# A change to a kernel

A Trainium2 kernel in raw Bass. Each change is traced through the code before it is run; then its result is given, and at the end why.

## The inputs

From the reference program:

~~~python
kernel_name = 'mk_hybrid_d1_jaxref_r8_6f90a3'
~~~

The reference program's inputs, by name, type and shape:

~~~text
L0_attn_a_x: float32 [4, 1024, 128]
L0_attn_a_w_attn: float32 [256, 128]
L0_attn_a_b_attn: float32 [256]
L0_attn_a_w_k2: float32 [128, 128]
L0_attn_a_b_k2: float32 [128]
L0_attn_a_w_proj: float32 [128, 128]
L0_attn_a_b_proj: float32 [128]
L0_attn_b_W_in: float32 [128, 512]
L0_attn_b_conv_w: float32 [256, 1, 4]
L0_attn_b_conv_b: float32 [256]
L0_attn_b_W_x: float32 [256, 96]
L0_attn_b_W_dt: float32 [64, 256]
L0_attn_b_b_dt: float32 [256]
L0_attn_b_A_log: float32 [256, 16]
L0_attn_b_D: float32 [256]
L0_attn_b_W_out: float32 [256, 128]
L0_ffn_sw1: float32 [128, 256]
L0_ffn_sw2: float32 [128, 256]
L0_ffn_sw3: float32 [256, 128]
L0_ffn_ew1: float32 [8, 128, 256]
L0_ffn_ew2: float32 [8, 128, 256]
L0_ffn_ew3: float32 [8, 256, 128]
L0_ffn_rw: float32 [128, 8]
L0_ffn_rb: float32 [8]
~~~

## The kernel

This version passes the check below. Parts that the changes do not touch are left out, as marked.

~~~python
from contextlib import ExitStack
import concourse.bass as bass
from concourse import mybir
ALU = mybir.AluOpType
ACT = mybir.ActivationFunctionType
AX = mybir.AxisListType
F32 = mybir.dt.float32
BF16 = mybir.dt.bfloat16
I32 = mybir.dt.int32
P = 128
B, T, D = 4, 1024, 128
N = B * T
HEADS, HD = 16, 8
GH = 4
GPB = HEADS // GH
GROUPS = B * GPB
BLK = T // P
# ... lines 18 to 27 left out
class Mem:
    def __init__(self, nc, ctx, stage):
        self.nc, self.ctx, self.stage, self.sems = nc, ctx, stage, []
    def sb(self, name, shape, dt=F32):
        return self.ctx.enter_context(self.nc.sbuf_tensor(f"{self.stage}_{name}", shape, dt))
    def ps(self, name, shape, dt=F32):
        return self.ctx.enter_context(self.nc.psum_tensor(f"{self.stage}_{name}", shape, dt))
    def sem(self, name):
        self.sems.append(self.ctx.enter_context(self.nc.semaphore(f"{self.stage}_{name}")))
# ... lines 37 to 78 left out
def now(v):
    return v.turns.at(v.a, v.b) if isinstance(v, Linear) else v
def constants(nc, m, dram):
# ... lines 82 to 90 left out
    with nc.Block() as block:
        @block.gpsimd
        def _(pool):
# ... lines 94 to 107 left out
            heads = c["same_head"][:].rearrange("p (g h d) -> p g h d", g=GPB, d=HD)
            for d in range(HD):
                nc.gpsimd.affine_select(out=heads, in_=heads, compare_op=ALU.not_equal, fill=1.0, base=-GH * d,
# ... lines 111 to 118 left out
def project(nc, dram, c, a):
    with ExitStack() as ctx:
# ... lines 121 to 150 left out
        def unit_of(t, i, k):
            at = ds(i * T + k * UNIT, UNIT) if not isinstance(i, int) else slice(i * T + k * UNIT, i * T + (k + 1) * UNIT)
# ... lines 153 to 155 left out
        with nc.Block() as block:
# ... lines 157 to 273 left out
            def _(act):
# ... lines 275 to 292 left out
                def second_part(i, k):
                    act.wait_ge(rest1[k], i + 1)
                    nc.scalar.activation(parts[k][:, :, 1, :], r[k][:], ACT.Copy).then_inc(part2[k], 1)
                    act.wait_ge(qa_ready[k], i + 1)
                    act.wait_ge(ka_ready[k], i + 1)
                    act.dma_start(dram["fT"][:, :, (ds(i * T + k * UNIT, UNIT) if not isinstance(i, int) else slice(i * T + k * UNIT, i * T + (k + 1) * UNIT))].rearrange("q p t -> p q t"),
                                  f[k][:, 2:4, :]).then_inc(f_stored[k], 16)
                turned(0, 0)
                features(0, 0)
                with act.Fori(0, B - 1) as i:
                    for k in range(2):
                        turned(*ahead(i, k))
                        features(*ahead(i, k))
                        second_part(i, k)
                turned(B - 1, 1)
                features(B - 1, 1)
                for k in range(2):
                    second_part(B - 1, k)
                for k in range(2):
                    act.wait_ge(f_stored[k], B * 16)
            @block.gpsimd
            def _(pool):
                for k in range(2):
                    nc.gpsimd.memset(vp[k][:], 1.0).then_inc(ones_ready, 1)
                nc.gpsimd.memset(power[:], -0.5).then_inc(ones_ready, 1)
                pool.wait_ge(ones_ready, 3)
                def rstd_of(i, k):
                    pool.wait_ge(mean[k], i * UPT + UPT)
                    if not isinstance(i, int) or i + k:
                        pool.wait_ge(rstd_ready[1 - k], i + k)
                    pool.wait_ge(xn_ready[k], i * UPT)
                    pool.sem_inc(passed, 1)
                    nc.gpsimd.tensor_scalar(veps[:], mv[k][:, :, 1], EPS, 1.0, ALU.add, ALU.mult).then_inc(veps_ready[k], 1)
                    pool.wait_ge(veps_ready[k], i + 1)
                    nc.gpsimd.tensor_tensor(rstd[k][:], veps[:], power[:], ALU.pow).then_inc(rstd_ready[k], 1)
                def split_last(i, k):
                    pool.wait_ge(part2[k], i + 1)
                    nc.gpsimd.tensor_tensor(parts[k][:, :, 2, :], r[k][:], parts[k][:, :, 1, :], ALU.subtract).then_inc(part3[k], 1)
                for k in range(2):
                    rstd_of(0, k)
                with pool.Fori(0, B - 1) as i:
                    for k in range(2):
                        rstd_of(i + 1, k)
                        split_last(i, k)
                for k in range(2):
                    split_last(B - 1, k)
        m.clear()
QW = 512
UNITS = [(0, j) for j in range(4)] + [(1, j) for j in range(8)]
UPG = len(UNITS)
STACKS = 4
RING = 4
SROWS = KROWS + PARTS
def rows_of(u):
    ch, j = UNITS[u]
    at = max(j * P, ch * QW)
    return at, (ch + 1) * QW - at
def on_diagonal(u):
    return rows_of(u)[0] == UNITS[u][1] * P
def steps_of(u):
    return [(u, (0, 1)), (u, (2, 3))] if rows_of(u)[1] > QW // 2 else [(u, (0, 1, 2, 3))]
STEPS = [s for u in range(UPG) for s in steps_of(u)]
SPG = len(STEPS)
ENDS = [max(n for n, s in enumerate(STEPS) if s[0] == u) for u in range(UPG)]
DIAGONALS = [u for u in range(UPG) if on_diagonal(u)]
DPG = len(DIAGONALS)
def row_tiles():
    out = []
    for half in range(2):
        for blk in range(BLK):
            w = min((blk + 1) * P - half * QW, QW)
            if w <= 0:
                continue
            per = QW // w if QW // w < 3 else GH
            out += [(blk, half, tuple(range(h, h + per)), w) for h in range(0, GH, per)]
    return out
ROWT = row_tiles()
NROW = len(ROWT)
TPG = NROW + 1
PV_LAG = 3
EARLY = 10
# ... lines 374 to 389 stand in the diff
        qs = [m.sb(f"qs{k}", [SROWS, GH, T], BF16) for k in range(STACKS)]
        ks = [m.sb(f"ks{k}", [SROWS, GH, T], BF16) for k in range(STACKS)]
        ones = m.sb("ones", [PARTS, GH * T], BF16)
        vc = [m.sb(f"vc{k}", [P, BLK, GH * (HD + 1)]) for k in range(2)]
        vw = [m.sb(f"vw{k}", [P, BLK, GH, 32]) for k in range(2)]
        nm = m.sb("nm", [P, GH, BLK])
        nm1 = m.sb("nm1", [P, GH, BLK // 2])
        nrest = m.sb("nrest", [P, GH * BLK])
        nparts = m.sb("nparts", [P, PARTS, GH * BLK], BF16)
        nrows = m.sb("nrows", [PARTS * GH * BLK, P], BF16)
        prob = [m.sb(f"prob{s}", [P, GH, QW]) for s in range(RING)]
        o = [m.sb(f"o{ch}", [P, QW]) for ch in range(2)]
        rec = [m.sb(f"rec{ch}", [P, UPT * GH]) for ch in range(2)]
        y = [m.sb(f"y{ch}", [P, UPT, GH, HD]) for ch in range(2)]
        ps_rows = [m.ps(f"ps_rows{s}", [P, QW]) for s in range(2)]
        ps_cols = [m.ps(f"ps_cols{s}", [P, 2, QW]) for s in range(2)]
        ps_o = [m.ps(f"ps_o{ch}", [P, QW]) for ch in range(2)]
        filled, passed, ones_ready, ones_stored = (m.sem(n) for n in ("filled", "passed", "ones_ready", "ones_st"))
        q_loaded, k_loaded = ([m.sem(f"{n}{k}") for k in range(STACKS)] for n in ("q_ld", "k_ld"))
        v_loaded, v_wide = m.pair("v_ld"), m.sem("v_wide")
        rows_done, rows_free = m.sem("rows_done"), m.sem("rows_free")
        joined, split_a, split_b, split_c, split_d = (m.sem(n) for n in ("joined", "split_a", "split_b", "split_c", "split_d"))
        max_stored = m.sem("max_st")
        cols_done, prob_done, masked, pv_done = (m.sem(n) for n in ("cols_done", "prob_done", "masked", "pv_done"))
        o_ready, turned, rec_ready, y_ready, y_stored = (m.pair(n) for n in ("o_ready", "turned", "rec", "y_ready", "y_st"))
        vp = dram["vp"].rearrange("(b j p) (g n) -> b g p j n", b=B, p=P, n=GH * (HD + 1))
        split = [dram["parts"][q * PARTS:(q + 1) * PARTS].rearrange("s b (g d h) t -> (b g) s d (h t)", g=GPB, h=GH) for q in range(2)]
        yar = dram["yar"].rearrange("g (c j p) n -> g c p j n", c=2, p=P)
        def load_stack(sp, g, k):
            for s in range(PARTS):
                at = s * PARTS * HD
                sp.dma_start(ks[k][at:at + PARTS * HD], split[1][g]).then_inc(k_loaded[k], 16)
                sp.dma_start(qs[k][at:at + PARTS * HD],
                             split[0][g, s].unsqueeze(0).broadcast_to([PARTS, HD, GH * T])).then_inc(q_loaded[k], 16)
        def store_max(sp, g, k):
            sp.wait_ge(rows_free, now(g * TPG + TPG))
            sp.dma_start(qs[k][KROWS:SROWS].rearrange("s h (j t) -> s (h j) t", t=P), nrows[:]).then_inc(max_stored, 16)
        def store_y(sp, g, at, ch):
            sp.wait_ge(y_ready[ch], now(g + 1))
            sp.sem_inc(passed, 1)
            sp.dma_start(yar[at, ch], y[ch][:].rearrange("p j h d -> p j (h d)")).then_inc(y_stored[ch], 16)
        def row_tile(g, k, n, loads):
            if n == 0:
                nc.tensor.wait_ge(q_loaded[k], now(loads * (PARTS * 16)))
                nc.tensor.wait_ge(k_loaded[k], now(loads * (PARTS * 16)))
            if not isinstance(g, int) or g * TPG + n >= 2:
                nc.tensor.wait_ge(rows_free, now(g * TPG + (n - 1)))
            blk, half, heads, w = ROWT[n]
            out = ps_rows[(k + n) % 2]
            plain = blk * P >= half * QW + w
            for x, h in enumerate(heads):
                done = nc.tensor.matmul(out[:, x * w:(x + 1) * w], qs[k][0:KROWS, h, blk * P:(blk + 1) * P],
                                        ks[k][0:KROWS, h, half * QW:half * QW + w], start=x == 0,
                                        stop=plain, skip_group_check=True)
            if not plain:
                for x, h in enumerate(heads):
                    done = nc.tensor.matmul(out[:, (x + 1) * w - P:(x + 1) * w], c["identb"][:], c["mask_rows"][:],
                                            start=False, stop=True, skip_group_check=True)
            done.then_inc(rows_done, 1)
        def turn_max(g, k):
            nc.tensor.wait_ge(split_d, now(g + 1))
            nc.tensor.wait_ge(rows_free, now(g * TPG + (NROW - 1)))
# ... lines 452 to 470 stand in the diff
            if u == 0:
                nc.tensor.wait_ge(v_wide, now(g + 1))
            if j == 0:
                nc.tensor.wait_ge(y_ready[ch], now(g * 1))
            if u in DIAGONALS:
                nc.tensor.wait_ge(masked, now(g * DPG + (DIAGONALS.index(u) + 1)))
            else:
                nc.tensor.wait_ge(prob_done, now(g * SPG + (ENDS[u] + 1)))
            last = (ch, j + 1) not in UNITS
            for h in range(GH):
                done = nc.tensor.matmul(ps_o[ch][32 * h:32 * h + 32, at - ch * QW:at - ch * QW + w], vw[k % 2][:, j, h, :],
                                        prob[u % RING][:, h, 0:w], start=j == 0, stop=last)
            done.then_inc(pv_done, 1)
        def turn_o(g, ch):
            nc.tensor.wait_ge(o_ready[ch], now(g + 1))
            for b in range(UPT):
                done = nc.tensor.transpose(ps_o[ch][:, b * P:(b + 1) * P], o[ch][:, b * P:(b + 1) * P], c["ident"][:])
            done.then_inc(turned[ch], 1)
        def max_tile(g, k, n):
            if n == 0:
                nc.vector.wait_ge(split_d, now(g * 1))
            nc.vector.wait_ge(rows_done, now(g * TPG + (n + 1)))
            blk, half, heads, w = ROWT[n]
            to = nm[:, heads[0]:heads[-1] + 1, blk] if half == 0 else nm1[:, heads[0]:heads[-1] + 1, blk - BLK // 2]
            nc.vector.tensor_reduce(to, ps_rows[(k + n) % 2][:, 0:len(heads) * w].rearrange("p (h w) -> p h w", w=w),
                                    AX.X, ALU.max, negate=True).then_inc(rows_free, 1)
        def split_max(dve, g):
            flat = nm[:].rearrange("p h j -> p (h j)")
            dve.wait_ge(rows_free, now(g * TPG + NROW))
            nc.vector.tensor_tensor(nm[:, :, BLK // 2:], nm[:, :, BLK // 2:], nm1[:], ALU.min).then_inc(joined, 1)
            dve.wait_ge(joined, now(g + 1))
            nc.vector.tensor_copy(nparts[:, 0, :], flat).then_inc(split_a, 1)
            dve.wait_ge(split_a, now(g + 1))
            nc.vector.tensor_tensor(nrest[:], flat, nparts[:, 0, :], ALU.subtract).then_inc(split_b, 1)
            dve.wait_ge(split_b, now(g + 1))
            nc.vector.tensor_copy(nparts[:, 1, :], nrest[:]).then_inc(split_c, 1)
            dve.wait_ge(split_c, now(g + 1))
            nc.vector.tensor_tensor(nparts[:, 2, :], nrest[:], nparts[:, 1, :], ALU.subtract).then_inc(split_d, 1)
        def keep_max(dve, g, k):
            dve.wait_ge(rows_done, now(g * TPG + TPG))
            dve.wait_ge(max_stored, now(g * 16))
            nc.vector.tensor_copy(nrows[:], turned_max(k)).then_inc(rows_free, 1)
        def divide(dve, g, ch):
            by_row = ps_o[ch][:].rearrange("p (n d) -> p n d", d=32)
            dve.wait_ge(turned[ch], now(g + 1))
            nc.vector.reciprocal(rec[ch][:], by_row[:, :, HD]).then_inc(rec_ready[ch], 1)
            dve.wait_ge(rec_ready[ch], now(g + 1))
            dve.wait_ge(y_stored[ch], now(g * 16))
            nc.vector.tensor_tensor(y[ch][:].rearrange("p j h d -> p (j h) d"), by_row[:, :, 0:HD],
                                    rec[ch][:].unsqueeze(2).broadcast_to([P, UPT * GH, HD]), ALU.mult).then_inc(y_ready[ch], 1)
        late = [u for u in range(UPG) if ENDS[u] + PV_LAG >= SPG]
# ... lines 522 to 538 stand in the diff
                    if prev and ENDS[u] + PV_LAG == s + SPG:
                        weighted(g - 1, (k - 1) % STACKS, u)
                if prev and s == turn_at[0]:
# ... lines 542 to 564 stand in the diff
                w = rows_of(u)[1]
                if heads[0] == 0 and (not isinstance(g, int) or g * UPG + u >= RING):
                    act.wait_ge(pv_done, now(g * UPG + (u - RING + 1)))
                act.wait_ge(cols_done, now(g * SPG + (s + 1)))
                nc.scalar.activation(prob[u % RING][:, heads[0]:heads[-1] + 1, 0:w],
                                     ps_cols[s % 2][:].rearrange("p b (x q) -> p (b x) q", x=len(heads) // 2)[:, :, 0:w],
                                     ACT.Exp).then_inc(prob_done, 1)
                if prev and s == keep_at[0]:
                    keep_o(act, g - 1, 1)
                if s == keep_at[1]:
                    keep_o(act, g, 0)
        def keep_o(act, g, ch):
            act.wait_ge(pv_done, now(g * UPG + (4 if ch == 0 else UPG)))
            act.wait_ge(turned[ch], now(g * 1))
            nc.scalar.activation(o[ch][:], ps_o[ch][:], ACT.Copy).then_inc(o_ready[ch], 1)
        def widen(pool, g, k, loads):
            pool.wait_ge(v_loaded[k % 2], now(loads * 16))
            if not isinstance(g, int) or g >= 2:
                pool.wait_ge(pv_done, now((g - 1) * UPG))
            pool.sem_inc(passed, 1)
            nc.gpsimd.tensor_copy(vw[k % 2][:, :, :, 0:HD + 1].rearrange("p j h n -> p (j h) n"),
                                  vc[k % 2][:].rearrange("p j (h n) -> p (j h) n", h=GH)).then_inc(v_wide, 1)
        def pool_group(pool, g, k, nxt, loads):
            for d, u in enumerate(DIAGONALS):
                pool.wait_ge(prob_done, now(g * SPG + (ENDS[u] + 1)))
                pool.sem_inc(passed, 1)
                nc.gpsimd.affine_select(out=prob[u % RING][:, :, 0:P], in_=prob[u % RING][:, :, 0:P], compare_op=ALU.is_ge, fill=0.0,
                                        base=0, pattern=[[0, GH], [1, P]], channel_multiplier=-1).then_inc(masked, 1)
                if nxt and d == DPG // 2 - 1:
                    widen(pool, g + 1, (k + 1) % STACKS, loads)
        def sp_group(sp, g, at, k, prev, nxt, stack, v):
            if stack:
                sp.wait_ge(cols_done, now(g * SPG))
                sp.sem_inc(passed, 1)
                load_stack(sp, at + 3, (k + 3) % STACKS)
            if v is not None:
                sp.wait_ge(v_wide, now(g + 1))
                sp.sem_inc(passed, 1)
                sp.dma_start(vc[k % 2][:], v).then_inc(v_loaded[k % 2], 16)
            if prev:
                store_y(sp, g - 1, at - 1, 1)
            store_y(sp, g, at, 0)
            if nxt:
                store_max(sp, g + 1, (k + 1) % STACKS)
        rounds = (GROUPS - 4) // 4
        with nc.Block() as block:
            @block.sync
            def _(sp):
                load_stack(sp, 0, 0)
                for k in range(2):
                    sp.dma_start(vc[k][:], vp[0, k]).then_inc(v_loaded[k], 16)
                load_stack(sp, 1, 1)
                sp.wait_ge(ones_ready, 1)
                for k in range(STACKS):
                    sp.dma_start(ks[k][KROWS:SROWS].rearrange("s h t -> s (h t)"), ones[:]).then_inc(ones_stored, 16)
                load_stack(sp, 2, 2)
                store_max(sp, 0, 0)
                sp_group(sp, 0, 0, 0, False, True, True, vp[0, 2])
                turns = Turns(sp, "attn_sp", ATTN_STRIDES)
                with sp.Fori(0, rounds) as turn:
                    for k in range(4):
                        g = Linear(turns, turn) * 4 + (k + 1)
                        sp_group(sp, g, turn * 4 + (k + 1), (k + 1) % 4, True, True, True,
                                 vp[turn + (k + 3) // 4, (k + 3) % 4])
                    turns.step()
                for g in range(GROUPS - 3, GROUPS):
                    last = g + 1 == GROUPS
                    sp_group(sp, g, g, g % 4, True, not last, False,
                             vp[(g + 2) // 4, (g + 2) % 4] if g + 2 < GROUPS else None)
                store_y(sp, GROUPS - 1, GROUPS - 1, 1)
                for ch in range(2):
                    sp.wait_ge(y_stored[ch], GROUPS * 16)
            @block.tensor
            def _(pe):
                for n in range(NROW):
                    row_tile(0, 0, n, 1)
                turn_max(0, 0)
                for n in range(EARLY):
                    row_tile(1, 1, n, 1)
                pe.wait_ge(ones_stored, STACKS * 16)
# ... lines 645 to 653 left out
                for u in late:
# ... lines 655 to 657 left out
            def _(dve):
                nc.vector.memset(ones[:], 1.0).then_inc(ones_ready, 1)
                for n in range(NROW):
                    max_tile(0, 0, n)
                split_max(dve, 0)
                keep_max(dve, 0, 0)
                for n in range(EARLY):
                    max_tile(1, 1, n)
# ... lines 666 to 703 left out
HALF = BLK // 2
MEM_STRIDES = sorted({1, 2, 7, 8, 16, 32, 64, 2 * PARTS * 16, 2 * PARTS * 16})
def memory(nc, dram, c, a):
    with ExitStack() as ctx:
# ... lines 708 to 750 left out
        def outputs(i, hg, b):
            t, half = hg * BLK + b, b // HALF
            out = ps_y[half][:, b % HALF, :]
            if b % HALF == 0:
                if hg:
                    nc.tensor.wait_ge(ym_ready, now(i * 8 + hg * 2 - 1 + half))
# ... lines 757 to 774 left out
        with nc.Block() as block:
# ... lines 776 to 798 left out
            def _(pe):
# ... lines 800 to 804 left out
                with pe.Fori(0, B) as turn:
# ... lines 806 to 826 left out
                    for half in range(2):
                        pe.wait_ge(ym_ready, now(i * 8 + 7 + half))
                        pe.wait_ge(x1_ready, now(i * 2 + half))
                        for b in range(half * HALF, (half + 1) * HALF):
# ... lines 831 to 837 left out
            def _(dve):
# ... lines 839 to 846 left out
                with dve.Fori(0, B) as turn:
# ... lines 848 to 861 left out
                    for half in range(2):
                        dve.wait_ge(p_done, now(i * 2 + half + 1))
                        dve.wait_ge(xb_ready, now(i * 1 + 1))
                        dve.wait_ge(x1_stored, now(i * 32 + half * 16))
                        nc.vector.tensor_tensor(x1[:, half * HALF:(half + 1) * HALF, :], ps_p[:], xb[:, half * HALF:(half + 1) * HALF, :],
# ... lines 867 to 869 left out
            def _(act):
                def batch(i, turn):
# ... lines 872 to 877 left out
                    if isinstance(i, int):
# ... lines 879 to 883 left out
                    for hg in range(GPB):
                        for half in range(2):
                            act.wait_ge(y_done, now(i * 32 + (hg * BLK + (half + 1) * HALF)))
                            nc.scalar.activation(ymT[:, hg, half * HALF * P:(half + 1) * HALF * P],
                                                 ps_y[half][:].rearrange("p j n -> p (j n)"), ACT.Copy).then_inc(ym_ready, 1)
                    for half in range(2):
                        at = turn * T + half * HALF * P
                        act.wait_ge(x1_ready, now(i * 2 + (half + 1)))
                        act.dma_start(dram["x1"][slice(at, at + HALF * P) if isinstance(at, int) else ds(at, HALF * P), :].rearrange("(j p) d -> p j d", p=P),
                                      x1[:, half * HALF:(half + 1) * HALF, :]).then_inc(x1_stored, 16)
# ... lines 894 to 907 left out
EXPERTS, HIDDEN, TOP = 8, 256, 2
# ... lines 909 to 921 left out
def unit_no(i, k):
    return slice(i * 2 + k, i * 2 + k + 1) if isinstance(i, int) else ds(i * 2 + k, 1)
def past(s, n):
    return not isinstance(s, int) or s >= n
# ... lines 926 to 937 left out
def route(nc, dram, c, a, stage, src, w, w_loaded, count, choice, t):
    with ExitStack() as ctx:
# ... lines 940 to 942 left out
        ones, before = m.sb("ones", [P, P], BF16), m.sb("before", [P, P], BF16)
# ... lines 944 to 978 left out
        def unit_of(t, i, k):
            at = ds(i * T + k * UNIT, UNIT) if not isinstance(i, int) else slice(i * T + k * UNIT, i * T + (k + 1) * UNIT)
# ... lines 981 to 1025 left out
        def place_dve(dve, i, k, turn):
# ... lines 1027 to 1043 left out
            nc.vector.tensor_copy(choice[:, slice(at, at + TOP * UPT) if isinstance(at, int) else ds(at, TOP * UPT)],
# ... lines 1045 to 1092 left out
        with nc.Block() as block:
            @block.sync
            def _(sp):
# ... lines 1096 to 1099 left out
                for h, n in enumerate(("sw1", "sw2")):
                    sp.dma_start(sw1[:, h, :], a[n]).then_inc(s_loaded, 16)
                sp.dma_start(sw3[:], a["sw3"].rearrange("(h p) n -> p h n", p=P)).then_inc(s_loaded, 16)
                for h, n in enumerate(("ew1", "ew2")):
# ... lines 1104 to 1260 left out
def table_memory(m):
# ... lines 1262 to 1267 left out
    total = m.sb("total", [P, 2 * B * TOP * UPT])
# ... lines 1269 to 1275 left out
    return {"tiles": tiles, "tilesi": tilesi, "ends": ends, "starts": starts, "onesv": onesv, "shift": shift, "jump": jump, "number": number, "total": total, "moved": moved, "result_row": result_row, "tile": tile, "enum": enum, "begun": begun, "over": over, "mine": mine, "local": local, "rows": rows, "eid": eid, "first": first, "at_expert": at_expert, "firsti": firsti}
def make_table(nc, dve, t, count, choice, step_dve, tabled):
    tiles, tilesi, ends, starts, onesv, shift = t["tiles"], t["tilesi"], t["ends"], t["starts"], t["onesv"], t["shift"]
    jump, number, total, moved, result_row, tile = t["jump"], t["number"], t["total"], t["moved"], t["result_row"], t["tile"]
    enum, begun, over, mine, local, rows = t["enum"], t["begun"], t["over"], t["mine"], t["local"], t["rows"]
    eid, first, at_expert, firsti = t["eid"], t["first"], t["at_expert"], t["firsti"]
    steps = 0
    def did(done):
        nonlocal steps
        steps += 1
        done.then_inc(step_dve, 1)
        dve.wait_ge(step_dve, steps)
# ... lines 1288 to 1311 left out
    for e in range(1, EXPERTS):
        did(nc.vector.tensor_scalar(moved[:], choice[:], float(e * REGION), jump[:, e:e + 1], ALU.is_ge, ALU.mult))
        last = choice if e == 1 else total
        did(nc.vector.tensor_tensor(total[:], last[:], moved[:], ALU.add))
    nc.vector.tensor_copy(result_row[:], total[:]).then_inc(tabled, 1)
def run_experts(nc, dram, c, stage, w, w_loaded, count, choice, t):
    with ExitStack() as ctx:
# ... lines 1319 to 1336 left out
        def number_of(i, q):
            return ds(i * AHEAD + q, 1) if not isinstance(i, int) else slice(i * AHEAD + q, i * AHEAD + q + 1)
        def rows_of(i, q):
            at = (i * AHEAD + q) * ROWS
            return slice(at, at + ROWS) if isinstance(i, int) else ds(at, ROWS)
# ... lines 1342 to 1354 left out
        with nc.Block() as block:
# ... lines 1356 to 1431 left out
            def _(act):
                turns = Turns(act, stage + "_act", EXPERT_STRIDES, first=1)
                def body(i, at, q, on):
                    s = i * AHEAD + q
                    if on[2]:
# ... lines 1437 to 1442 left out
                        act.dma_start(dram["ey"][rows_of(ti, tq), :].rearrange("(j p) d -> p j d", p=P), out[z][:]).then_inc(stored[z], 16)
# ... lines 1444 to 1458 left out
def join(nc, dram, stage, dst):
    with ExitStack() as ctx:
# ... lines 1461 to 1465 left out
        half = m.sb("half", [P, UPT, D])
        out = [m.sb(f"out{k}", [P, UPT, D]) for k in range(2)]
        pos_loaded, gate_loaded, half_ready, out_ready, stored = (m.pair(n) for n in ("pos_ld", "gate_ld", "half", "out", "stored"))
        passed = m.sem("passed")
        gathered = dram[stage + "_got"]
        def unit_of(t, i, k):
            at = ds(i * T + k * UNIT, UNIT) if not isinstance(i, int) else slice(i * T + k * UNIT, i * T + (k + 1) * UNIT)
            return t[at, :].rearrange("(j p) d -> p j d", p=P)
        with nc.Block() as block:
            @block.sync
            def _(sp):
                def loads(i, k):
                    sp.wait_ge(gathered[k], i * 128)
                    sp.dma_start(pos[k][:].rearrange("p n j -> p (n j)"), dram["pos"][unit_no(i, k)].rearrange("u p n -> (u p) n")).then_inc(pos_loaded[k], 16)
                    sp.wait_ge(out_ready[k], i * UPT)
                    sp.dma_start(gate[k][:].rearrange("p n j -> p (n j)"), dram["gate"][unit_no(i, k)].rearrange("u p n -> (u p) n")).then_inc(gate_loaded[k], 16)
                    sp.dma_start(base[k][:], unit_of(dram["base"], i, k)).then_inc(gate_loaded[k], 16)
# ... lines 1483 to 1485 left out
                for k in range(2):
                    loads(0, k)
                with sp.Fori(0, B - 1) as i:
                    for k in range(2):
                        store(i, k)
                        loads(i + 1, k)
# ... lines 1492 to 1512 left out
            def _(dve):
                turns = Turns(dve, stage + "_dve", JOIN_STRIDES)
                with dve.Fori(0, B) as turn:
                    i = Linear(turns, turn)
                    for k in range(2):
# ... lines 1518 to 1524 left out
                        for j in range(UPT):
                            nc.vector.scalar_tensor_tensor(half[:, j, :], y[k][:, 0, j, :], gate[k][:, 0, j:j + 1], base[k][:, j, :],
                                                           ALU.mult, ALU.add).then_inc(half_ready[k], 1)
                        for j in range(UPT):
                            dve.wait_ge(half_ready[k], now(i * UPT + j + 1))
                            nc.vector.scalar_tensor_tensor(out[k][:, j, :], y[k][:, 1, j, :], gate[k][:, 1, j:j + 1], half[:, j, :],
# ... lines 1531 to 1540 left out
INNER, STATES, TAPS, DT_RANK = 256, 16, 4, 64
# ... lines 1542 to 1549 left out
def scan(nc, dram, c, a, src, dst):
    with ExitStack() as ctx:
# ... lines 1552 to 1819 left out
        def pe_unit(i, k, first, more):
            (pi, pk), (ni, nk) = (i - 1, 1) if k == 0 else (i, 0), after(i, k)
            for n in range(STATES):
# ... lines 1823 to 1827 left out
                if more:
                    for part in AT.get(n, []):
                        prepare_pe(ni, nk, part)
        def dve_unit(dve, i, k, first, more):
            (pi, pk), (ni, nk) = (i - 1, 1) if k == 0 else (i, 0), after(i, k)
            for n in range(STATES):
# ... lines 1834 to 1838 left out
                if more:
                    for part in AT.get(n, []):
                        prepare_dve(dve, ni, nk, part)
        def act_unit(act, i, k, more):
            for n in range(STATES):
                core_act(act, i, k, n)
                if more:
                    for part in AT.get(n, []):
# ... lines 1847 to 1853 left out
        with nc.Block() as block:
            @block.sync
            def _(sp):
                sp.dma_start(x[0][:], src[0:UNIT, :].rearrange("(j p) d -> p j d", p=P)).then_inc(x_loaded[0], 16)
                sp.dma_start(x[1][:], src[UNIT:2 * UNIT, :].rearrange("(j p) d -> p j d", p=P)).then_inc(x_loaded[1], 16)
                loads = [(win[:], a["W_in"]), (taps[:], a["conv_w"].rearrange("n o t -> o n t").broadcast_to([P, INNER, TAPS])),
# ... lines 1860 to 1862 left out
                loads += [(wbc[:, :, s, :], a["W_x"][:, DT_RANK:].rearrange("(c p) n -> p c n", p=P)) for s in range(PARTS)]
                for to, what in loads:
# ... lines 1865 to 1962 left out
def build(nc, x, w_attn, b_attn, w_k2, b_k2, w_proj, b_proj, W_in, conv_w, conv_b, W_x, W_dt, b_dt, A_log, D_skip, W_out,
          sw1, sw2, sw3, ew1, ew2, ew3, rw, rb, y):
    rows = x.rearrange("b t d -> (b t) d")
    def scratch(name, shape, dt=F32):
        return nc.dram_tensor(name, shape, dt).ap()
# ... lines 1968 to 1988 left out
def kernel(**inputs):
# ... lines 1990 to 1995 left out
    for name in _INS:
        a = _np.ascontiguousarray(inputs[name])
        arrays[f"in_{name}_dram"] = a
        args.append(nc.dram_tensor(f"in_{name}_dram", a.shape, _mybir.dt.from_np(a.dtype), kind="ExternalInput").ap())
    for i, (shape, dtype) in enumerate(_OUTS):
        dt = _mybir.dt.from_np(_np.dtype(dtype))
        args.append(nc.dram_tensor(f"out_{i}_dram", shape, dt, kind="ExternalOutput").ap())
# ... lines 2003 to 2005 left out
~~~

## The check

Each version is built for the chip and then run in the instruction-level simulator with its race detector on. The run must end, and the outputs must be finite and agree with the reference within bounds. A version can fail by a data race, a semaphore race, a deadlock, NaN or inf, wrong values, a read of memory that it has not written, or a refusal by the build. The simulator fills memory that was never written with NaN and refuses most reads of bytes that still belong to an earlier tile.

## Change 1, to the kernel above

~~~diff
--- before.py
+++ after.py
@@ -374,16 +374,26 @@
 ROW_STEPS = 12
 TURN_STEP = 13
 ATTN_STRIDES = sorted({4, 8, 16, 4 * TPG, 4 * SPG, 4 * UPG, 4 * DPG, 64})
-def rows_at(s):
-    late = NROW - EARLY
-    here, there = [], []
-    for n in range(EARLY, NROW):
-        if (n - EARLY) * ROW_STEPS // late == s:
-            here.append(n)
-    for n in range(EARLY):
-        if TURN_STEP + n * (SPG - TURN_STEP) // EARLY == s:
-            there.append(n)
-    return here, there
+def slot_costs():
+    pv_at = {}
+    for u in range(UPG):
+        pv_at[(ENDS[u] + PV_LAG) % SPG] = pv_at.get((ENDS[u] + PV_LAG) % SPG, 0) + 4 * rows_of(u)[1]
+    out = {}
+    for s, (u, heads) in enumerate(STEPS):
+        half = len(heads) // 2 * rows_of(u)[1]
+        out[s, 0], out[s, 1], out[s, 2] = half, half + pv_at.get(s, 0) / 2, pv_at.get(s, 0) / 2
+    return out
+def spread(numbers, steps):
+    cost = slot_costs()
+    slots = [(s, p) for s in steps for p in range(3)]
+    total, at, out = sum(cost[q] for q in slots), 0, {}
+    for q in slots:
+        at += cost[q]
+        done = sum(len(v) for v in out.values())
+        out[q] = numbers[done:max(done, round(at * len(numbers) / total))]
+    return out
+ROWS_HERE = spread(list(range(EARLY, NROW)), range(ROW_STEPS))
+ROWS_THERE = spread(list(range(EARLY)), range(TURN_STEP, SPG))
 def attention(nc, dram, c):
     with ExitStack() as ctx:
         m = Mem(nc, ctx, "attn")
@@ -452,19 +462,21 @@
             nc.tensor.transpose(turned_max(k), nparts[:].rearrange("p s n -> p (s n)"), c["identb"][:]).then_inc(rows_done, 1)
         def turned_max(k):
             return ps_rows[(k + NROW) % 2][:].bitcast(BF16)[0:PARTS * GH * BLK, 0:P]
-        def col_step(g, k, s):
+        def col_half(g, k, s, half):
             u, heads = STEPS[s]
             j = UNITS[u][1]
             at, w = rows_of(u)
-            if s == 0:
+            if s == 0 and half == 0:
                 nc.tensor.wait_ge(max_stored, now(g * 16 + 16))
-            if not isinstance(g, int) or g * SPG + s >= 2:
+            if half == 0 and (not isinstance(g, int) or g * SPG + s >= 2):
                 nc.tensor.wait_ge(prob_done, now(g * SPG + (s - 1)))
-            out = ps_cols[s % 2][:].rearrange("p b (x q) -> p (b x) q", x=len(heads) // 2)
-            for x, h in enumerate(heads):
+            per = len(heads) // 2
+            out = ps_cols[s % 2][:, half, :].rearrange("p (x q) -> p x q", x=per)
+            for x, h in enumerate(heads[half * per:(half + 1) * per]):
                 done = nc.tensor.matmul(out[:, x, 0:w], ks[k][:, h, j * P:(j + 1) * P], qs[k][:, h, at:at + w],
                                         start=True, stop=True, skip_group_check=True)
-            done.then_inc(cols_done, 1)
+            if half == 1:
+                done.then_inc(cols_done, 1)
         def weighted(g, k, u):
             ch, j = UNITS[u]
             at, w = rows_of(u)
@@ -522,17 +534,20 @@
         keep_at = (ENDS[UPG - 1] + PV_LAG - SPG + 2, ENDS[3] + PV_LAG + 1)
         turn_at = (keep_at[0] + 1, keep_at[1] + 1)
         def pe_group(g, k, loads, prev, nxt, nxt2):
+            def row_slot(s, p):
+                if nxt:
+                    for n in ROWS_HERE.get((s, p), []):
+                        row_tile(g + 1, (k + 1) % STACKS, n, loads(1))
+                if nxt2:
+                    for n in ROWS_THERE.get((s, p), []):
+                        row_tile(g + 2, (k + 2) % STACKS, n, loads(2))
             for s in range(SPG):
-                col_step(g, k, s)
-                here, there = rows_at(s)
-                if nxt:
-                    for n in here:
-                        row_tile(g + 1, (k + 1) % STACKS, n, loads(1))
+                col_half(g, k, s, 0)
                 if nxt and s == TURN_STEP:
                     turn_max(g + 1, (k + 1) % STACKS)
-                if nxt2:
-                    for n in there:
-                        row_tile(g + 2, (k + 2) % STACKS, n, loads(2))
+                row_slot(s, 0)
+                col_half(g, k, s, 1)
+                row_slot(s, 1)
                 for u in range(UPG):
                     if ENDS[u] + PV_LAG == s:
                         weighted(g, k, u)
@@ -542,23 +557,27 @@
                     turn_o(g - 1, 1)
                 if s == turn_at[1]:
                     turn_o(g, 0)
+                row_slot(s, 2)
         def dve_group(dve, g, k, prev, nxt, nxt2):
+            def max_slot(s, p):
+                if nxt:
+                    for n in ROWS_HERE.get((s, p), []):
+                        max_tile(g + 1, (k + 1) % STACKS, n)
+                if nxt2:
+                    for n in ROWS_THERE.get((s, p), []):
+                        max_tile(g + 2, (k + 2) % STACKS, n)
             for s in range(SPG):
-                here, there = rows_at(s)
-                if nxt:
-                    for n in here:
-                        max_tile(g + 1, (k + 1) % STACKS, n)
-                if nxt and s == ROW_STEPS - 1:
-                    split_max(dve, g + 1)
-                if nxt and s == TURN_STEP:
-                    keep_max(dve, g + 1, (k + 1) % STACKS)
-                if nxt2:
-                    for n in there:
-                        max_tile(g + 2, (k + 2) % STACKS, n)
                 if prev and s == turn_at[0] + 1:
                     divide(dve, g - 1, 1)
                 if s == turn_at[1] + 1:
                     divide(dve, g, 0)
+                if nxt and s == TURN_STEP:
+                    keep_max(dve, g + 1, (k + 1) % STACKS)
+                max_slot(s, 0)
+                max_slot(s, 1)
+                max_slot(s, 2)
+                if nxt and s == ROW_STEPS - 1:
+                    split_max(dve, g + 1)
         def act_group(act, g, k, prev):
             for s in range(SPG):
                 u, heads = STEPS[s]
~~~

### Trace

1. Hunks in order.
 - `rows_at` is replaced by `slot_costs`, `spread`, `ROWS_HERE` and `ROWS_THERE`: host-side placement of row tiles in slots (s, p).
 - `col_step` becomes `col_half`: `ps_cols`, waits on `max_stored` and `prob_done`, increment of `cols_done`.
 - `pe_group`: row tiles now stand between the two halves, after the second half, and after `weighted`/`turn_o`. Touches `ps_rows`, `rows_free`, `rows_done`.
 - `dve_group`: `divide` and `keep_max` come first in a step, then three slots, then `split_max`. Touches `ps_rows`, `ps_o`, `nm`, `nrows`, `y`.

2. Constants. Widths are 512, 384, 256, 128 for ch 0, and 512 five times, 384, 256, 128 for ch 1. Widths above 256 give two steps, so SPG = 6 + 14 = 20. `ENDS` = 1, 3, 4, 5, 7, 9, 11, 13, 15, 17, 18, 19. `weighted` falls at s = 4, 6, 7, 8, 10, 12, 14, 16, 18 and, for the previous group, 0, 1, 2. `keep_at` = (4, 9) and `turn_at` = (5, 10), so divides are at 6 and 11. Row tiles: half 0 gives 1+2+4+4+16 = 27, half 1 gives 1+2+4+4 = 11. NROW = 38 and TPG = 39.

3. Does `spread` place every tile once, in order? Costs for s = 0: 512, 512+768, 768. Steps 0 to 11 sum to 2560, 2048, 1280, 768, 3072, 512, 2560, 2048, 1536, 1024, 3072, 1024 = 21504, so 768 per tile for 28 tiles.
 - (0,0): 512/768 rounds to 1, so n = 10. (0,1): 1792/768 rounds to 2, n = 11. (0,2): 2560/768 rounds to 3, n = 12.
 - (10,2): 20480/768 = 26.67 gives 27. (11,0) adds none. (11,1): 21504/768 = 28, so n = 37. (11,2) has cost 0 and adds none.
 - The later range, 13 to 19, sums to 1024+3072+1024+2816+768+3072+512 = 12288, or 1228.8 per tile. (13,0) rounds 0.42 to 0. (13,1) rounds 0.83 to 1, n = 0. The end reaches 10.
 All values are halves of integers, exact in float, so the last round gives the full length. `numbers[done:max(done, ...)]` is contiguous. None is lost or repeated.

4. Does `col_half` write what `col_step` wrote? For heads (0,1), the old view had x = 1, so index 0 was bank 0 and index 1 bank 1. Now per = 1 and `ps_cols[s % 2][:, half, :]` has the same banks. For four heads, q = 256, and heads 0, 1 lie in bank 0, heads 2, 3 in bank 1, as before. Every matmul stays in one bank: w ≤ 512 or w ≤ 256 at offset 256. All have `start=True, stop=True`, so nothing accumulates. The Exp read, `p b (x q) -> p (b x) q`, matches this order.

5. Can Exp read bank 0 before the first half has landed? The only increment is on the last matmul of half 1, and ACT waits `cols_done` for g*20+s+1. The Trainium skill's TensorE page states that matmuls start and complete in program order, so an increment on the later one covers the earlier half, even with row matmuls between. The count is still one per step: after s = 19 it is g*20+20, which `sp_group` wants before it reloads a stack.

6. Is the write to `ps_cols` in half 1 guarded, having lost its own wait? Half 0 waited `prob_done` ≥ g*20+s-1, which means Exp of s-2 is complete, the last reader of both banks of that parity. Half 1 comes later on the same queue. At s = 0 and 1 of group 0 the buffer is fresh. The `max_stored` wait stands before the first half of s = 0, ahead of every read of `qs` rows KROWS on.

7. `ps_rows` reuse. Tile n waits `rows_free` ≥ g*39+n-1, so tile n-2 has been read. `turn_max` uses parity (k+38)%2, last held by n = 36, and waits for 37 frees. Tile 0 of the next group has parity (k+1)%2, last held by n = 37, and waits g*39+38. These counts hold only if DVE frees in exactly the PE order. PE: HERE tiles 10 to 37 through (11,1), `turn_max` at 13 before `row_slot(13, 0)`, then 0 to 9 of the next group. DVE: the same slots (s,0), (s,1), (s,2), `split_max` at the end of 11, `keep_max` at the head of 13, then the slots. Same order, and the rows of one tile are never split across slots.

8. `split_max` had stood after the tiles of step 11, and still does: its `rows_free` wait of g*39+38 is met by tile 37 at (11,1). Were it before slot (11,1), it would hang; it is not. Its chain `joined` to `split_d` is intact, and tile 0 of the following group waits `split_d` before overwriting `nm`.

9. Can the moved `divide` calls close a cycle? At DVE s = 6, `divide(g-1, 1)` wants `turned[1]`, issued by PE at s = 5. PE up to there needs row tiles through (5,1), all freed by DVE before s = 6. PE's `turn_o` at 5 needs `o_ready[1]` from ACT at s = 4, which needs `cols_done` for s = 4 and `pv_done` g*12, from `weighted` at s = 2. All are earlier. (5,2) has cost 0, and even a tile there would stand after `turn_o` in PE and before `divide` in DVE. At s = 11, `divide(g, 0)` wants `turned[0]` from PE s = 10, behind ACT s = 9 and `pv_done` g*12+4 from s = 8. Closed likewise.

10. The SP side. `divide(g-1, 1)` wants `y_stored[1]` ≥ (g-1)*16, set by `store_y(g-2, 1)` in the previous `sp_group`, ahead of `store_max(g)`, which PE already needed at s = 0. `divide(g, 0)` wants `store_y(g-1, 0)`, also before that `store_max`. `keep_max(g+1)` wants `max_stored` (g+1)*16, the same event. No edge points forward.

11. `ps_o` collisions. PE's next write to `ps_o[1]` is u = 4 at s = 10, waiting `y_ready[1]` ≥ g, the divide at s = 6. For `ps_o[0]`, u = 0 at s = 4 of g+1 waits `y_ready[0]` ≥ g+1, the divide at s = 11 of g. Neither wait moved. DVE reaches both divides without needing those PE writes: slots up to (5,2) and up to (10,2). The second case has row tiles after `weighted` at s = 10, whose wait needs only the s = 6 divide, already behind DVE.

12. Ends of the run. Groups with `nxt` false skip HERE tiles, `turn_max`, `split_max` and `keep_max` on both engines; `nxt2` false skips THERE on both. The prologue issues tiles 0 to 9 of group 1 on both engines, and HERE starts at EARLY = 10. q/k loads for tile 0 of g+2 were issued in `sp_group(g-1)`, behind `cols_done` ≥ (g-1)*20, met before PE reaches (13,1). The PE and DVE callers are partly left out, but the signatures of both group functions are unchanged.

13. Forecast. No increment is added or dropped, no memory grows, and the PE and DVE sequences stay in step. The riskiest new access is the bank 0 write of a column step, signalled only after the interleaved row matmuls; `if half == 1: done.then_inc(cols_done, 1)` with in-order matmul completion closes it. The version is expected to pass.

Verdict before the run: it passes the check (chance of passing: 94 in 100).

### Result

The version passed the check. It also gave the right result on a Trainium2 chip.

## Why change 1 passed

A near version failed with a data race:

~~~text
RaceCondition: Single-core race (core 0)
READ(attn_nrows) without proper synchronization with prior op WRITE(attn_nrows) which is DVE instruction #222, but this READ is only synchronized with DVE instructions through #221. The current op is SDMA packets on HWDGE queue of SP (qSPDynamicHW) engines 0,1,2 (#70 on engine 0).
Prior Instruction I-3674 : DVE TensorCopy wait:S[attn_max_st]>=16 out=[dt.bfloat16@attn_nrows_set:[[128, 96], [1, 128]]] in=[dt.bfloat16@attn_ps_rows1_set:[[1024, 96], [1, 128]]]  update:S[attn_rows_free]++1
[cut]
~~~

From that version to this one:

~~~diff
--- before.py
+++ after.py
@@ -382,5 +382,5 @@
     for s, (u, heads) in enumerate(STEPS):
         half = len(heads) // 2 * rows_of(u)[1]
-        out[s, 0], out[s, 1], out[s, 2] = half, half, pv_at.get(s, 0)
+        out[s, 0], out[s, 1], out[s, 2] = half, half + pv_at.get(s, 0) / 2, pv_at.get(s, 0) / 2
     return out
 def spread(numbers, steps):
@@ -544,9 +544,9 @@
             for s in range(SPG):
                 col_half(g, k, s, 0)
+                if nxt and s == TURN_STEP:
+                    turn_max(g + 1, (k + 1) % STACKS)
                 row_slot(s, 0)
                 col_half(g, k, s, 1)
                 row_slot(s, 1)
-                if nxt and s == TURN_STEP:
-                    turn_max(g + 1, (k + 1) % STACKS)
                 for u in range(UPG):
                     if ENDS[u] + PV_LAG == s:
@@ -572,8 +572,8 @@
                 if s == turn_at[1] + 1:
                     divide(dve, g, 0)
+                if nxt and s == TURN_STEP:
+                    keep_max(dve, g + 1, (k + 1) % STACKS)
                 max_slot(s, 0)
                 max_slot(s, 1)
-                if nxt and s == TURN_STEP:
-                    keep_max(dve, g + 1, (k + 1) % STACKS)
                 max_slot(s, 2)
                 if nxt and s == ROW_STEPS - 1:
~~~

The fragile place is step 13, where `turn_max` and `keep_max` share the counting semaphores `rows_done` and `rows_free` with the row tiles. `store_max` waits `rows_free` for `g * TPG + TPG`, so the 39th increment of a group must be the one on `tensor_copy(nrows[:], ...)`. `ROWS_THERE` puts tile 0 of group g+2 in slot (13,1): 1024/1228.8 rounds to 1. Here DVE runs `keep_max` before `max_slot(s, 0)`, and PE runs `turn_max` before `row_slot(s, 0)`, so both hold ordinal 39.

In the near version both calls stood after slot 1. Tile 0 of group 2 then supplied the 39th `rows_free` of group 1, SP's wait was met, and the DMA could read `nrows` before the copy. That fits the message: the prior write waits `attn_max_st` >= 16 and reads `attn_ps_rows1`, which is `keep_max` for group 1, and the reader is ordered only through DVE #221, likely that tile's reduce. The PE move matters too: `keep_max` waits `rows_done` for the same ordinal, so tile 0 ahead of `turn_max` would meet it. The cost change leaves slot (13,1) alone, since no `weighted` falls at step 13. The deciding rule comes from the code: a wait on a shared counter names an ordinal, not an instruction.

The trace in hindsight. The forecast was right. Step 7 decided it, by placing `turn_max` and `keep_max` ahead of slot (13,0) on their engines. Its test, that DVE frees in the same order as PE, is not enough alone: the near version kept both orders equal and still raced, because SP's `store_max` counts `rows_free` as well. Step 10 looked at `store_max` only for cycles, and step 13 named bank 0 of `ps_cols` as the riskiest access, so the main risk was closed only in part. The result settles the doubts over cycles at the moved `divide` calls and the caller lines left out.

To carry over. When work that increments a shared counting semaphore is moved, recount for every waiter, including a DMA queue on a third engine, which instruction supplies the awaited ordinal; equal order on producer and consumer does not settle it.
